# A change to a kernel

A Trainium2 kernel in raw Bass. Each change is traced through the code before it is run; then its result is given, and at the end why.

## The inputs

From the reference program:

~~~python
kernel_name = 'mk_prb_d1_jaxref_r4_2e98cc'
~~~

The reference program's inputs, by name, type and shape:

~~~text
L0_attn_x: float32 [4, 1024, 256]
L0_attn_Wq: float32 [256, 256]
L0_attn_bq: float32 [256]
L0_attn_Wk: float32 [256, 256]
L0_attn_bk: float32 [256]
L0_attn_Wv: float32 [256, 256]
L0_attn_bv: float32 [256]
L0_ffn_Wg: float32 [16, 256]
L0_ffn_We_gate: float32 [16, 128, 256]
L0_ffn_We_up: float32 [16, 128, 256]
L0_ffn_We_down: float32 [16, 256, 128]
L0_ffn_Ws_gate: float32 [512, 256]
L0_ffn_Ws_up: float32 [512, 256]
L0_ffn_Ws_down: float32 [256, 512]
L0_ffn_Wsg: float32 [1, 256]
~~~

## The kernel

This version passes the check below. Parts that the changes do not touch are left out, as marked.

~~~python
from contextlib import ExitStack
import numpy as np
import concourse.bass as bass
from concourse import mybir
F32 = mybir.dt.float32
F32R = mybir.dt.float32r
BF16 = mybir.dt.bfloat16
I32 = mybir.dt.int32
U32 = mybir.dt.uint32
ALU = mybir.AluOpType
ACT = mybir.ActivationFunctionType
X = mybir.AxisListType.X
P = 128
NB, NT, D = 4, 1024, 256
TILES = NB * NT // P
BT = NT // P
KD = D // P
NE, HID = 16, 128
SH = 512
SJ = SH // P
TOPK = 2
CT = 4
CHUNK = CT * P
NCH = TILES // CT
BLOCKS = TOPK * TILES + NE
PAIRS = BLOCKS // 2
RC = NE + 2
EPS = 1e-5
XR = 4
XF = 4
BANK = 512
HI, LO = 0, 1
PASSES = ((HI, HI), (HI, LO), (LO, HI))
def shape_constants():
    p = np.arange(P)
    col = np.arange(TILES * NE)
    j, e = p // NE, p % NE
    before = [(e[:, None] == col[None, :] % NE) & (P // NE * c + j[:, None] < col[None, :] // NE)
              for c in range(TILES * NE // P)]
    bf = np.concatenate([
        (p[:, None] < p[None, :]),
        np.ones((P, 2), bool),
        (e[:, None] == np.arange(NE)[None, :]),
        *before,
    ], axis=1).astype(np.float32)
    f = np.concatenate([
        np.eye(P, dtype=np.float32),
        np.tile(np.arange(NE, dtype=np.float32), (P, 1)),
        np.tile((np.arange(NE)[None, :] <= np.arange(NE)[:, None]).reshape(-1).astype(np.float32), (P, 1)),
        np.tile(np.arange(BLOCKS, dtype=np.float32), (P, 1)),
    ], axis=1)
    return f, bf
class Signal:
    def __init__(self, sem):
        self.sem, self.count = sem, 0
class Queue:
    def __init__(self):
        self.steps = []
    def __call__(self, waits, fn, signal=None, by=1):
        event = None
        if signal is not None:
            signal.count += by
            event = (signal, signal.count)
        self.steps.append(([w for w in waits if w is not None], fn, signal, by))
        return event
    def emit(self, engine):
        seen = {}
        for waits, fn, signal, by in self.steps:
            for s, value in waits:
                if seen.get(s, 0) < value:
                    engine.wait_ge(s.sem, value)
                    seen[s] = value
            ins = fn(engine)
            if signal is not None:
                ins.then_inc(signal.sem, by)
def build(nc, x, Wq, bq, Wk, bk, Wv, bv, Wg, We_gate, We_up, We_down, Ws_gate, Ws_up, Ws_down, Wsg,
          const_f, const_b, out):
    ctx = ExitStack()
    with ctx:
        top = [(nc.sbuf_base + 63) // 64 * 64]
        def region(nbytes):
            at = top[0]
            top[0] += (nbytes + 31) // 32 * 32
            assert top[0] <= nc.sbuf_usable_end, top[0]
            return at
        def at(name, off, shape, dt=F32):
            return nc.alloc_sbuf_tensor_at(name, shape, dt, offset=off)
        def own(name, shape, dt=F32):
            size = 4 if dt in (F32, F32R, I32, U32) else 2
            return at(name, region(size * int(np.prod(shape[1:]))), shape, dt)
        acc = own("acc", [P, TILES, D])
        EWC = 3 * D
        r_ew = region(NE * 2 * EWC * 4)
        r_w = region(24576)
        r_h = region(16384)
        r_xt = region(16384)
        r_xn = region(4096)
        r_st = region(6144)
# ... lines 99 to 101 left out
        stage_s = at("stage_s", r_h, [P, 3, 4 * D])
        xT = at("xT", r_xt, [P, 2, 2, KD, CHUNK], F32R)
        xn = at("xn", r_xn, [P, CT, D])
        stage_e = at("stage_e", r_st, [P, 2, 3 * D])
        xTf = at("xTf", r_ew + 4 * 2 * EWC * 4, [P, XF, BANK])
        xn_r = at("xn_r", r_ew + 6 * 2 * EWC * 4, [P, XF, 2, D])
        last_e = r_ew + (NE - 1) * 2 * EWC * 4
        cb_before = at("cb_before", last_e, [P, TILES * NE // P, TILES * NE], BF16)
# ... lines 110 to 112 left out
        top8 = at("top8", last_e3, [P, TILES, 8])
        idx8 = at("idx8", last_e3 + 1024, [P, TILES, 8], U32)
        hot = at("hot", last_e3 + 2048, [P, 3, TILES, NE], BF16)
        tot_b = at("tot_b", last_e3 + 5120, [P, TILES * NE // P, P], BF16)
        lg = at("lg", last_e3 - 2 * EWC * 4, [P, TILES, RC])
        blk_tmp = at("blk_tmp", last_e2, [P, BLOCKS, NE])
        xg = at("xg", r_xn, [P, XR, 2, D])
        xgT = at("xgT", r_xt, [P, 2, 2, 2 * KD * P], F32R)
        silg = at("silg", r_h, [P, 2, 2, HID])
        hg = at("hg", r_h + 2048, [P, 2, 2, HID])
        hgT = at("hgT", r_h + 4096, [P, 2, 2, 2 * P], F32R)
        yg = at("yg", r_h + 8192, [P, XR, 2, D])
        wqkv = at("wqkv", r_w, [P, 2, 3, KD, D], F32R)
        xbT = [at("xbT_hi", r_w + 12288, [P, KD, NT], F32R),
               at("xbT_lo", r_xt + 8192, [P, KD, NT], F32R)]
        xr = at("xr", r_w + 20480, [P, CT, D])
        qT = at("qT", r_ew, [P, 2, KD, NT], F32R)
        kT = at("kT", r_ew + 16384, [P, 2, 2, KD, NT], F32R)
        vv = at("vv", r_ew + 49152, [P, 2, 2, BT, D], F32R)
        pT = at("pT", r_ew + 81920, [P, 2, 2, NT], F32R)
        pr = at("pr", r_h, [P, 2, NT])
        vf = at("vf", r_h + 8192, [P, CT, D])
        ys = at("ys", r_xn, [P, 2, 2, D])
        cf = own("cf", [P, P + NE + NE * NE + BLOCKS])
        ident = cf[:, 0:P]
        iota_e = cf[:, P:P + NE]
        tri_e = cf[:, P + NE:P + NE + NE * NE]
        iota_b = cf[:, P + NE + NE * NE:]
        cb = own("cb", [P, P + 2 + NE], BF16)
        earlier = cb[:, 0:P]
        ones = cb[:, P:P + 1]
        same_e = cb[:, P + 2:P + 2 + NE]
        CB = P + 2 + NE
        router = own("router", [P, KD, RC])
        sil = own("sil", [P, 2, BANK])
        mv = own("mv", [P, TILES, 2])
        st6 = own("st6", [P, TILES, 6])
        var_q = own("var_q", [P, TILES])
        std0 = own("std0", [P, TILES])
        fetched = own("fetched", [P, 1])
        quot = own("quot", [P, TILES])
        negm = own("negm", [P, TILES])
        std1 = own("std1", [P, TILES])
        rstd = own("rstd", [P, TILES])
        ek = own("ek", [P, TOPK, TILES])
        gap = own("gap", [P, TILES])
        score = own("score", [P, 3, TILES])
        slotf = own("slotf", [P, TOPK, TILES])
        slot = own("slot", [P, TOPK, TILES], U32)
        nblk_i = own("nblk_i", [P, 2, NE], I32)
        nblk = own("nblk", [P, 3, NE])
        tri_tmp = slot_tmp
        blk_f = own("blk_f", [P, BLOCKS])
        blk_e = own("blk_e", [P, BLOCKS], I32)
        bqk = own("bqk", [P, 2, KD])
        bqs = own("bqs", [P, KD])
        bvb = own("bvb", [P, D])
        nmax = own("nmax", [P, 2])
        lsum = own("lsum", [P, 2])
        rsum = own("rsum", [P, 2])
        router_in = at("router_in", r_st, [P, D])
        stage_qkv = [at("stage_q", r_w + 20480, [P, KD, D]), at("stage_k", r_w + 22528, [P, KD, D]),
                     at("stage_v", r_xn + 2 * D * 4 * XR, [P, KD, D])]
        zero = at("zero", r_xt + 8192, [P, 2 * D * 2])
        ps = ctx.enter_context(nc.psum_tensor("ps", [P, 8, BANK], F32))
        xtab = nc.dram_tensor("xtab", (BLOCKS * P, D), F32, kind="Internal").ap()
        ytab = nc.dram_tensor("ytab", (BLOCKS * P, D), F32, kind="Internal").ap()
        def sig(name):
            return Signal(ctx.enter_context(nc.semaphore(name)))
        pe, act, dve, pool, sp = (Queue() for _ in range(5))
        x_t = x.rearrange("(i p) d -> p i d", p=P)
        out_t = out.rearrange("(i p) d -> p i d", p=P)
        s_cf, s_cb, s_ri = sig("const_f_loaded"), sig("const_b_loaded"), sig("router_loaded")
        s_x = [sig(f"x_loaded{c}") for c in range(NCH)]
        s_ss = [sig(f"shared_w_loaded{n}") for n in range(3)]
        s_bias = sig("bias_loaded")
        s_se = [sig(f"expert_w_loaded{n}") for n in range(2)]
        s_zero = sig("zero_made")
        s_zf = sig("table_zeroed")
        def load(q, dst, src, signal, waits=()):
            return q(waits, lambda e: e.dma_start(dst, src), signal, 16)
        def load_x(q, c):
            return load(q, acc[:, CT * c:CT * c + CT, :], x_t[:, CT * c:CT * c + CT, :], s_x[c])
        x_in = [load_x(sp, 0)]
        const_in = load(act, cf[:, :], const_f, s_cf)
        x_in += [load_x(act, 1)]
        x_in += [load_x(sp, c) for c in range(2, NCH)]
        router_zeroed = pool([], lambda e: e.memset(router_in[:, :], 0.0), sig("router_in_zeroed"))
        zero_made = pool([], lambda e: e.memset(zero[:, :], 0.0), s_zero)
        load(act, router_in[0:NE, :], Wg, s_ri, [router_zeroed])
        router_in_ev = load(act, router_in[NE:NE + 1, :], Wsg, s_ri)
        for n, w in enumerate((Ws_gate, Ws_up)):
            load(sp, stage_s[:, n, :].rearrange("p (r c) -> p r c", c=D),
                 w.rearrange("(r p) c -> p r c", p=P), s_ss[n])
        load(sp, stage_s[:, 2, :].rearrange("p (r c) -> p r c", c=SH),
             Ws_down.rearrange("(r p) c -> p r c", p=P), s_ss[2])
        load(sp, cb[:, :], const_b[:, 0:CB], s_cb)
        cb_in = load(sp, cb_before[:, :, :], const_b[:, CB:].rearrange("p (c n) -> p c n", n=TILES * NE), s_cb)
        for n, b in enumerate((bq, bk)):
            sp([], lambda e, n=n, b=b: e.dma_start(bqk[:, n, :], b.rearrange("(k p) -> p k", p=P),
                                                   allow_slow_non_contiguous=True), s_bias, 16)
        bias_in = load(sp, bvb[:, :], bass.AP(tensor=bv.tensor, offset=bv.offset, ap=[[0, P], [1, D]]), s_bias)
        def zero_table():
            zrows = 4 * P
            for n in range(BLOCKS * P // zrows):
                ev = load(sp, xtab[n * zrows:(n + 1) * zrows, :].rearrange("(p r) d -> p (r d)", p=P),
                          zero[:, :], s_zf, [zero_made])
            return ev
        a_hi, d_lo = sig("hi_written"), sig("lo_written")
        def split(src, hi, lo, waits, scale=None, bias=None, out_waits=()):
            if bias is not None:
                f = lambda e: e.activation(hi, src, ACT.Identity, bias=bias)
            elif scale is not None:
                f = lambda e: e.activation(hi, src, ACT.Copy, scale=scale)
            else:
                f = lambda e: e.activation(hi, src, ACT.Copy)
            hi_done = act([*waits, *out_waits], f, a_hi)
            hif = hi.bitcast(F32)
            if bias is not None:
                g = lambda e: e.scalar_tensor_tensor(out=lo, in0=src, scalar=bias, in1=hif,
                                                     op0=ALU.add, op1=ALU.subtract)
            elif scale is not None:
                g = lambda e: e.scalar_tensor_tensor(out=lo, in0=src, scalar=scale, in1=hif,
                                                     op0=ALU.mult, op1=ALU.subtract)
            else:
                g = lambda e: e.tensor_tensor(lo, src, hif, ALU.subtract)
            return dve([hi_done], g, d_lo)
        def product(dst, stationary, moving, waits, signal=None, steps=KD):
            n, total, ev = 0, steps * len(PASSES), None
            for k in range(steps):
                for a, b in PASSES:
                    last = n == total - 1
                    ev = pe(waits if n == 0 else [],
                            lambda e, a=a, b=b, k=k, n=n, last=last: e.matmul(
                                dst, stationary(a, k), moving(b, k), start=(n == 0), stop=last),
                            signal if last else None)
                    n += 1
            return ev
        def turn(dst, srcs, waits, signal):
            ev = None
            for n, s in enumerate(srcs):
                last = n == len(srcs) - 1
                ev = pe(waits if n == 0 else [],
                        lambda e, n=n, s=s: e.transpose(dst[:, n * P:(n + 1) * P], s, ident),
                        signal if last else None)
            return ev
        p_t = sig("transposed")
        t_free = [None] * 4
        t_banks = [0, 1, 2, 3]
        t_next = [0]
        def turn_bank():
            t_next[0] += 1
            return t_banks[t_next[0] % len(t_banks)]
        def turn_and_split(srcs, hi, lo, waits, scale=None, out_waits=()):
            b = turn_bank()
            n = len(srcs) * P
            ready = turn(ps[:, b, :], srcs, [*waits, t_free[b]], p_t)
            t_free[b] = split(ps[:, b, 0:n], hi, lo, [ready], scale=scale, out_waits=out_waits)
            return t_free[b]
        act([zero_made], lambda e: e.activation(fetched[:, :], zero[:, 0:1], ACT.Sqrt))
        p_r, a_r = sig("router_turned"), sig("router_copied")
        def turn_router():
            last = ps[:, 7, :]
            t = turn(last, [router_in[:, k * P:(k + 1) * P] for k in range(KD)], [const_in, router_in_ev], p_r)
            return act([t], lambda e: e.activation(
                router[:, :, :], last[:, 0:KD * P].rearrange("p (k n) -> p k n", k=KD)[:, :, 0:RC], ACT.Copy), a_r)
        d_st, d_mv, d_var, a_std = sig("stats"), sig("mean_var"), sig("var_eps"), sig("std")
        d_rec, d_std1, d_std2, d_rstd = sig("rec_std"), sig("std_a"), sig("std_b"), sig("rstd")
        d_xn, a_xn, d_negm = sig("normed"), sig("normed_a"), sig("neg_mean")
        rstd_ev, std_ev, negm_ev = [None] * NCH, [None] * NCH, [None] * NCH
        def stats(c):
            ts = slice(CT * c, CT * c + CT)
            for i in range(CT * c, CT * c + CT):
                s = dve([x_in[c]], lambda e, i=i: e.bn_stats(st6[:, i, :], acc[:, i, :]), d_st)
            for i in range(CT * c, CT * c + CT):
                m = dve([s], lambda e, i=i: e.bn_aggr(mv[:, i, :], st6[:, i, :]), d_mv)
            v = dve([m], lambda e: e.tensor_scalar(var_q[:, ts], mv[:, ts, 1], EPS, 0.25, ALU.add, ALU.mult), d_var)
            std_ev[c] = act([v], lambda e: e.activation(std0[:, ts], var_q[:, ts], ACT.Sqrt), a_std)
        def inverse_std(c):
            ts = slice(CT * c, CT * c + CT)
            r = dve([std_ev[c]], lambda e: e.reciprocal(quot[:, ts], std0[:, ts]), d_rec)
            r = dve([r], lambda e: e.tensor_tensor(quot[:, ts], quot[:, ts], var_q[:, ts], ALU.mult), d_std1)
            r = dve([r], lambda e: e.tensor_tensor(std1[:, ts], quot[:, ts], std0[:, ts], ALU.add), d_std2)
            rstd_ev[c] = dve([r], lambda e: e.reciprocal(rstd[:, ts], std1[:, ts]), d_rstd)
            negm_ev[c] = dve([rstd_ev[c]], lambda e: e.scalar_tensor_tensor(
                out=negm[:, ts], in0=mv[:, ts, 0], scalar=-1.0, in1=rstd[:, ts], op0=ALU.mult, op1=ALU.mult), d_negm)
        def norm(dst, src, i, waits, signal):
            return dve([rstd_ev[i // CT], *waits], lambda e: e.tensor_scalar(
                dst, src, mv[:, i, 0:1], rstd[:, i:i + 1], ALU.subtract, ALU.mult), signal)
        a_xf, p_lg, d_lg = sig("xTf_copied"), sig("logits"), sig("logits_copied")
        d_top, d_idx = sig("top_found"), sig("top_index_found")
        xn_free = [[] for _ in range(CT)]
        xnr_free = [None] * XF
        xf_free = [None] * XF
        xf_ready = {}
        QT = TILES // 4
        def tokens_turn(g):
            r, b = g % XF, turn_bank()
            i, j = 2 * g, 2 * g + 1
            by_v = norm(xn_r[:, r, 0, :], acc[:, i, :], i, [xnr_free[r]], d_xn)
            by_a = act([negm_ev[j // CT], xnr_free[r]], lambda e: e.activation(
                xn_r[:, r, 1, :], acc[:, j, :], ACT.Identity, bias=negm[:, j:j + 1], scale=rstd[:, j:j + 1]), a_xn)
            ready = turn(ps[:, b, :], [xn_r[:, r, n, k * P:(k + 1) * P] for n in range(2) for k in range(KD)],
                         [by_v, by_a, t_free[b]], p_t)
            xnr_free[r] = ready
            xf_ready[g] = act([ready, xf_free[r]], lambda e: e.activation(xTf[:, r, :], ps[:, b, :], ACT.Copy), a_xf)
            t_free[b] = xf_ready[g]
        def logits(g):
            r = g % XF
            for n, i in enumerate((2 * g, 2 * g + 1)):
                q = i // QT
                dst = ps[:, 4 + q, (i % QT) * RC:(i % QT + 1) * RC]
                for k in range(KD):
                    src = xTf[:, r, (n * KD + k) * P:(n * KD + k + 1) * P]
                    ev = pe([xf_ready[g], router_ready], lambda e, dst=dst, src=src, k=k: e.matmul(
                        dst, src, router[:, k, :], start=(k == 0), stop=(k == KD - 1)),
                        p_lg if (n, k) == (1, KD - 1) else None)
            xf_free[r] = ev
            return ev
        def best_experts(q, done):
            cp = dve([done], lambda e: e.tensor_copy(
                lg[:, q * QT:(q + 1) * QT, :], ps[:, 4 + q, 0:QT * RC].rearrange("p (t n) -> p t n", n=RC)), d_lg)
            for i in range(q * QT, (q + 1) * QT):
                m = dve([cp], lambda e, i=i: e.max(top8[:, i, :], lg[:, i, 0:NE]), d_top)
            for i in range(q * QT, (q + 1) * QT):
                n = dve([m], lambda e, i=i: e.max_index(idx8[:, i, :], top8[:, i, :], lg[:, i, 0:NE]), d_idx)
            return n
        def shared_weights(n):
            if n < 2 * KD:
                w, k = divmod(n, KD)
                srcs = [stage_s[:, w, r * D + k * P:r * D + (k + 1) * P] for r in range(SJ)]
            else:
                w = 2
                srcs = [stage_s[:, 2, r * SH + k * P:r * SH + (k + 1) * P]
                        for k in (2 * (n - 2 * KD), 2 * (n - 2 * KD) + 1) for r in range(KD)]
            cols = slice(n * BANK, (n + 1) * BANK)
            return turn_and_split(srcs, sw[:, HI, cols], sw[:, LO, cols], [const_in, (s_ss[w], 16)])
        stage_free = [None, None]
        ew_loaded, ew_ready = [None] * NE, [None] * NE
        def expert_load(x_):
            r = x_ % 2
            load(sp, stage_e[:, r, 0:D], We_gate[x_], s_se[r], [stage_free[r]])
            load(sp, stage_e[:, r, D:2 * D], We_up[x_], s_se[r])
            ew_loaded[x_] = load(sp, stage_e[:, r, 2 * D:3 * D].rearrange("p (r h) -> p r h", h=HID),
                                 We_down[x_].rearrange("(r p) h -> p r h", p=P), s_se[r])
        def expert_turn(x_, out_waits=()):
            r = x_ % 2
            srcs = [stage_e[:, r, n * D + k * P:n * D + (k + 1) * P] for k in range(KD) for n in range(2)]
            turn_and_split(srcs, ew[:, x_, HI, 0:2 * D], ew[:, x_, LO, 0:2 * D], [ew_loaded[x_]], out_waits=out_waits)
            srcs = [stage_e[:, r, 2 * D + n * P:2 * D + (n + 1) * P] for n in range(2)]
            ew_ready[x_] = turn_and_split(srcs, ew[:, x_, HI, 2 * D:], ew[:, x_, LO, 2 * D:], [], out_waits=out_waits)
            stage_free[r] = (p_t, p_t.count)
            if x_ + 2 < NE:
                expert_load(x_ + 2)
        stats(0)
        stats(1)
        inverse_std(0)
        for g in range(TILES // 2 + 1):
            if g < TILES // 2:
                tokens_turn(g)
                if g == 0:
                    router_ready = turn_router()
                    stage_free[:] = [router_ready] * 2
                    expert_load(0)
                    expert_load(1)
                    table_zeroed = zero_table()
                if g % 2 == 0 and g // 2 + 2 < NCH:
                    stats(g // 2 + 2)
                if g % 2 == 1 and g // 2 + 1 < NCH:
                    inverse_std(g // 2 + 1)
            if 8 <= g < 14:
                sw_all = shared_weights(g - 8)
            if g > 0:
                done = logits(g - 1)
                if 2 * g % QT == 0 and g < TILES // 2:
                    best_experts(2 * g // QT - 1, done)
        t_banks[:] = [0, 1]
        d_small = sig("routing_step")
        p_small = sig("routing_product")
        def small(waits, fn):
            last = (d_small, d_small.count) if d_small.count else None
            return dve([*waits, last], fn, d_small)
        def chosen():
            for k in range(TOPK):
                b = small([lg_ready], lambda e, k=k: e.tensor_copy(ek[:, k, :], idx8[:, :, k]))
            g = small([], lambda e: e.tensor_tensor(gap[:, :], top8[:, :, 0], top8[:, :, 1], ALU.subtract))
            for k in range(TOPK):
                c = small([b], lambda e, k=k: e.tensor_tensor(
                    hot[:, k, :, :], iota_e.unsqueeze(1).to_broadcast([P, TILES, NE]),
                    ek[:, k, :].unsqueeze(2).to_broadcast([P, TILES, NE]), ALU.is_equal))
            both = small([c], lambda e: e.tensor_tensor(hot[:, 2, :, :], hot[:, 0, :, :], hot[:, 1, :, :], ALU.add))
            a_sc = sig("scores")
            act([g], lambda e: e.activation(score[:, 0, :], gap[:, :], ACT.Sigmoid))
            act([], lambda e: e.activation(score[:, 1, :], gap[:, :], ACT.Sigmoid, scale=-1.0))
            scores_ready = act([lg_ready], lambda e: e.activation(score[:, 2, :], lg[:, :, NE], ACT.Sigmoid), a_sc)
            return both, scores_ready
        def ranks(both):
            per = P // NE
            for n in range(TILES // per):
                t = pe([both, cb_in], lambda e, n=n: e.matmul(
                    ps[:, 7, n:n + 1], hot[:, 2, n * per:(n + 1) * per, :], ones, start=True, stop=True),
                    p_small if n == TILES // per - 1 else None)
            tb = small([t], lambda e: e.tensor_copy(
                tot_b[:, :, :], ps[:, 7, 0:TILES // per].unsqueeze(2).to_broadcast([P, TILES // per, P])))
            pe([], lambda e: e.matmul(ps[:, 6, :], earlier, hot[:, 2, :, :], start=True, stop=False))
            for n in range(TILES // per):
                r = pe([tb], lambda e, n=n: e.matmul(ps[:, 6, :], tot_b[:, n, :], cb_before[:, n, :],
                                                     start=False, stop=(n == TILES // per - 1)))
            for n in range(TILES // per):
                r = pe([tb], lambda e, n=n: e.matmul(ps[:, 7, 16:16 + NE], tot_b[:, n, :], same_e,
                                                     start=(n == 0), stop=(n == TILES // per - 1)),
                       p_small if n == TILES // per - 1 else None)
            return r
        def slots(r):
            a = small([r], lambda e: e.tensor_scalar(nblk_i[:, 0, :], ps[:, 7, 16:16 + NE], float(P - 1), None, ALU.add))
            a = small([a], lambda e: e.tensor_scalar(nblk_i[:, 1, :], nblk_i[:, 0, :], 7, None, ALU.logical_shift_right))
            nb = small([a], lambda e: e.tensor_copy(nblk[:, 0, :], nblk_i[:, 1, :]))
            tt = slot_tmp[:, 0:NE, :]
            a = small([nb], lambda e: e.tensor_tensor(
                tt, tri_e.rearrange("p (a b) -> p a b", b=NE),
                nblk[:, 0, :].unsqueeze(1).to_broadcast([P, NE, NE]), ALU.mult))
            a = small([a], lambda e: e.tensor_reduce(nblk[:, 1, :], tt, X, ALU.add))
            a = small([a], lambda e: e.tensor_tensor(nblk[:, 2, :], nblk[:, 1, :], nblk[:, 0, :], ALU.subtract))
            s = small([a], lambda e: e.scalar_tensor_tensor(
                out=slot_tmp[:, :, :], in0=nblk[:, 2, :].unsqueeze(1).to_broadcast([P, TILES, NE]), scalar=float(P),
                in1=ps[:, 6, :].rearrange("p (t n) -> p t n", n=NE), op0=ALU.mult, op1=ALU.add))
            blk2 = blk_tmp[:, 0:TILES, :]
            for k in range(TOPK):
                m = small([s], lambda e, k=k: e.tensor_tensor(blk2, slot_tmp[:, :, :], hot[:, k, :, :], ALU.mult))
                m = small([m], lambda e, k=k: e.tensor_reduce(slotf[:, k, :], blk2, X, ALU.add))
            slots_ready = small([m], lambda e: e.tensor_copy(slot[:, :, :], slotf[:, :, :]))
            m = small([a, m], lambda e: e.tensor_tensor(
                blk_tmp[:, :, :], nblk[:, 1, :].unsqueeze(1).to_broadcast([P, BLOCKS, NE]),
                iota_b.unsqueeze(2).to_broadcast([P, BLOCKS, NE]), ALU.is_le))
            m = small([m], lambda e: e.tensor_reduce(blk_f[:, :], blk_tmp[:, :, :], X, ALU.add))
            blk_ready = small([m], lambda e: e.tensor_scalar(blk_e[:, :], blk_f[:, :], float(NE - 1), None, ALU.min))
            return slots_ready, blk_ready
        xT_ready = [None] * NCH
        xT_free = [None, table_zeroed]
        s_sc = [sig(f"scattered{n}") for n in range(CT)]
        def tokens_normed(c):
            for n in range(CT):
                i = CT * c + n
                normed = norm(xn[:, n, :], acc[:, i, :], i, xn_free[n], d_xn)
            return normed
        def tokens_in(c, normed):
            for k in range(KD):
                xT_ready[c] = turn_and_split(
                    [xn[:, n, k * P:(k + 1) * P] for n in range(CT)],
                    xT[:, c % 2, HI, k, :], xT[:, c % 2, LO, k, :], [normed],
                    out_waits=[xT_free[c % 2]])
            for n in range(CT):
                xn_free[n] = [(p_t, p_t.count)]
        def scatter(c, normed):
            for n in range(CT):
                i = CT * c + n
                for k in range(TOPK):
                    ev = pool([slots_ready, table_zeroed, normed], lambda e, i=i, n=n, k=k: e.indirect_dma_start(
                        out=xtab, out_offset=bass.IndirectOffsetOnAxis(ap=slot[:, k, i:i + 1], axis=0),
                        in_=xn[:, n, :], in_offset=None, bounds_check=BLOCKS * P - 1, oob_is_err=True),
                        s_sc[n], 16)
                xn_free[n].append(ev)
        p_g, p_u, a_sil, d_h, p_d, d_sh = (sig(n) for n in (
            "gate", "up", "silu", "hidden", "shared_down", "shared_added"))
        a_hh, d_hl = sig("hidden_hi"), sig("hidden_lo")
        h_free = [None, None]
        h_ready = [None] * SJ
        hT_free = [sw_all]
        turns = [0]
        def gate_up(c, j):
            r = turns[0] % 2
            turns[0] += 1
            bg, bu = 2 + 2 * r, 3 + 2 * r
            gcol = lambda b, k: sw[:, b, k * SH + j * P:k * SH + (j + 1) * P]
            ucol = lambda b, k: sw[:, b, (KD + k) * SH + j * P:(KD + k) * SH + (j + 1) * P]
            mov = lambda b, k: xT[:, c % 2, b, k, :]
            gate = product(ps[:, bg, :], gcol, mov, [xT_ready[c], sw_all, gu_free[r]], p_g)
            up = product(ps[:, bu, :], ucol, mov, [], p_u)
            if j == SJ - 1:
                xT_free[c % 2] = up
            s = act([gate, h_free[r]], lambda e: e.activation(sil[:, r, :], ps[:, bg, :], ACT.Silu), a_sil)
            h = dve([s, up], lambda e: e.tensor_tensor(sil[:, r, :], sil[:, r, :], ps[:, bu, :], ALU.mult), d_h)
            gu_free[r] = h
            return j, r, h
        def hidden(j, r, h):
            hi = act([h, hT_free[0]], lambda e: e.activation(hT[:, HI, j, :], sil[:, r, :], ACT.Copy), a_hh)
            h_ready[j] = dve([hi], lambda e: e.tensor_tensor(
                hT[:, LO, j, :], sil[:, r, :], hT[:, HI, j, :].bitcast(F32), ALU.subtract), d_hl)
            h_free[r] = h_ready[j]
        def down(c):
            for n in range(CT):
                b = 6 + n // 2
                st = lambda a, j, n=n: hT[:, a, j, n * P:(n + 1) * P]
                mo = lambda a, j: sw[:, a, 2 * KD * SH + j * D:2 * KD * SH + (j + 1) * D]
                done = product(ps[:, b, (n % 2) * D:(n % 2 + 1) * D], st, mo,
                               [h_ready[SJ - 1], down_free[n // 2]] if n % 2 == 0 else [], p_d, steps=SJ)
                if n % 2:
                    for m in (n - 1, n):
                        i = CT * c + m
                        down_free[n // 2] = dve(
                            [done, scores_ready, xT_ready[c]], lambda e, i=i, m=m, b=b: e.scalar_tensor_tensor(
                                out=acc[:, i, :], in0=ps[:, b, (m % 2) * D:(m % 2 + 1) * D],
                                scalar=score[:, 2, i:i + 1], in1=acc[:, i, :], op0=ALU.mult, op1=ALU.add), d_sh)
            hT_free[0] = done
        gu_free = [t_free[3], (d_lg, d_lg.count)]
        normed = tokens_normed(0)
        tokens_in(0, normed)
        lg_ready = best_experts(3, done)
        both, scores_ready = chosen()
        held = [gate_up(0, 0)]
        ranked = ranks(both)
        slots_ready, blk_ready = slots(ranked)
        down_free = [slots_ready, blk_ready]
        scatter(0, normed)
        late = list(range(NE))
        for c in range(NCH):
            for j in range(SJ):
                if (c, j) != (0, 0):
                    held.append(gate_up(c, j))
                if j == (0 if c else 2) and c + 1 < NCH:
                    normed = tokens_normed(c + 1)
                if j == 1 and c > 0:
                    down(c - 1)
                if j >= 1:
                    for h in held:
                        hidden(*h)
                    held = []
                if j == (1 if c else 3) and c + 1 < NCH:
                    tokens_in(c + 1, normed)
                    scatter(c + 1, normed)
                if j in (2, 3) and late:
                    x_ = late.pop(0)
                    expert_turn(x_, [blk_ready, scores_ready])
        all_scattered = [(s, s.count) for s in s_sc]
        s_xg = [sig(f"block_loaded{n}") for n in range(XR)]
        s_yg = [sig(f"block_stored{n}") for n in range(XR)]
        p_bt, p_bg, p_bh, p_by = (sig(n) for n in ("blk_turned", "blk_gate_up", "blk_h_turned", "blk_down"))
        a_bs, d_bh = sig("blk_silu"), sig("blk_hidden")
        q_by = [sig("blk_copied_v"), sig("blk_copied_a")]
        bt_free = list(t_free)
        xg_free = [(p_t, p_t.count)] * XR
        xgT_ready, h_done, hgT_ready = [None] * PAIRS, [None] * PAIRS, [None] * PAIRS
        xgT_free = [(p_u, p_u.count)] * 2
        ew_all = ew_ready[NE - 1]
        expert_of = {}
        def blk_load(b):
            q = b % XR
            return load(sp, xg[:, q, :, :], xtab[b * 2 * P:(b + 1) * 2 * P, :].rearrange("(n p) d -> p n d", p=P),
                        s_xg[q], [*all_scattered, xg_free[q]])
        def blk_turn(b, loaded):
            r, q = b % 2, b % XR
            t = turn(ps[:, r, :], [xg[:, q, n, k * P:(k + 1) * P] for n in range(2) for k in range(KD)],
                     [loaded, bt_free[r]], p_bt)
            xg_free[q] = t
            bt_free[r] = split(ps[:, r, :], xgT[:, r, HI, :], xgT[:, r, LO, :], [t], out_waits=[xgT_free[r]])
            xgT_ready[b] = bt_free[r]
        def read_experts(e, b):
            _, values = nc.values_load_multi_w_load_instructions(
                blk_e[0:1, 2 * b:2 * b + 4], engines=[mybir.EngineType.PE], min_val=0, max_val=NE - 1,
                skip_runtime_bounds_check_because="the chip clamps each block's expert to the last one")
            for n, value in enumerate(values):
                expert_of[2 * b + n] = value
        def weights(b, n, part, c0, width):
            return ew[:, bass.ds(expert_of[2 * b + n], 1), part, c0:c0 + width].rearrange("p a c -> p (a c)")
        def blk_gate_up(b):
            r = b % 2
            if b % 2 == 0:
                pe([blk_ready], lambda e: read_experts(e, b))
            for n in range(2):
                for q, (k, (a, w)) in enumerate([(k, pw) for k in range(KD) for pw in PASSES]):
                    last = q == KD * len(PASSES) - 1
                    done = pe([xgT_ready[b], ew_all, bg_free[r]], lambda e, n=n, k=k, a=a, w=w, q=q, last=last: e.matmul(
                        ps[:, 2 + r, n * D:(n + 1) * D], xgT[:, r, a, (n * KD + k) * P:(n * KD + k + 1) * P],
                        weights(b, n, w, k * 2 * HID, 2 * HID), start=(q == 0), stop=last), p_bg if last else None)
            xgT_free[r] = done
            gu = ps[:, 2 + r, :].rearrange("p (n c) -> p n c", n=2)
            s = act([done, silg_free[r]], lambda e: e.activation(silg[:, r, :, :], gu[:, :, 0:HID], ACT.Silu), a_bs)
            h = dve([s, hg_free[r]], lambda e: e.tensor_tensor(
                hg[:, r, :, :], silg[:, r, :, :], gu[:, :, HID:2 * HID], ALU.mult), d_bh)
            silg_free[r] = bg_free[r] = h_done[b] = h
        def blk_hidden(b):
            r = b % 2
            t = turn(ps[:, 4 + r, :], [hg[:, r, n, :] for n in range(2)], [h_done[b], bh_free[r]], p_bh)
            hg_free[r] = t
            bh_free[r] = split(ps[:, 4 + r, 0:2 * P], hgT[:, r, HI, :], hgT[:, r, LO, :], [t], out_waits=[hgT_free[r]])
            hgT_ready[b] = bh_free[r]
# ... lines 599 to 614 left out
        SCALE = float(D) ** -0.5
# ... lines 616 to 623 left out
        def attention_weights(n):
            b, ld = n % 2, wqkv_in[n]
            t = turn(ps[:, b, :], [stage_qkv[n][:, r, k * P:(k + 1) * P] for k in range(KD) for r in range(KD)],
                     [ld, bt_free[b]], p_bt)
            w_ready[n] = bt_free[b] = split(
                ps[:, b, :], wqkv[:, HI, n, :, :].rearrange("p k d -> p (k d)"),
                wqkv[:, LO, n, :, :].rearrange("p k d -> p (k d)"), [t], scale=SCALE if n == 0 else None)
            if n == 1:
                xr_free.append(t)
        def batch_load(b, u):
            i = b * BT + u * CT
            batch["loaded"] = load(sp, xr[:, :, :], x_t[:, i:i + CT, :], s_xr, xr_free)
        def batch_norm(b, u):
            for n in range(CT):
                batch["normed"] = norm(xr[:, n, :], xr[:, n, :], b * BT + u * CT + n, [batch["loaded"]], d_xr)
        def batch_tokens(b, u, banks, free):
            normed = batch["normed"]
            cols = slice(u * CHUNK, (u + 1) * CHUNK)
            evs = []
            for k in range(KD):
                t = turn(ps[:, banks[k], :], [xr[:, n, k * P:(k + 1) * P] for n in range(CT)],
                         [normed, *free[k]], p_xr)
                evs.append(split(ps[:, banks[k], :], xbT[HI][:, k, cols], xbT[LO][:, k, cols], [t],
                                 out_waits=batch["xbT_free"]))
            xr_free[:] = [t]
            batch["xbT_ready"] = evs[-1]
            return evs
        def first_tokens(u):
            bt_free[:] = batch_tokens(0, u, (0, 1), [[bt_free[0]], [bt_free[1]]])
# ... lines 653 to 685 left out
        ring = [0]
# ... lines 687 to 689 left out
        def ring_slot():
            r = ring[0] % 2
            ring[0] += 1
            return r, 2 * r
# ... lines 694 to 729 left out
        def unit(b, u):
            if u < 2:
                r, b0 = ring_slot()
                ring_free[r] = batch_tokens(b, u, (b0, b0 + 1), [ring_free[r], ring_free[r]])[-1:]
            else:
                heads(b, u)
# ... lines 736 to 774 left out
        def weigh(n):
            b, w = n // BT, n % 2
            done = product(ps[:, 6 + w, 0:D], lambda a, k: pT[:, w, a, k * P:(k + 1) * P],
                           lambda a, k: vv[:, b % 2, a, k, :], [pT_ready[n], v_ready[b], z_free[w]], p_pv, steps=BT)
            pv_done[n] = done
            z_free[w] = dve([done, rs_done[n], shared_done], lambda e: e.scalar_tensor_tensor(
                out=acc[:, n, :], in0=ps[:, 6 + w, 0:D], scalar=rsum[:, w:w + 1], in1=acc[:, n, :],
                op0=ALU.mult, op1=ALU.add), d_z)
            return z_free[w]
# ... lines 784 to 787 left out
        def gather(i):
            r = i % 2
            for k in range(TOPK):
                ev = pool([*y_stored, ys_free[r]], lambda e, k=k: e.indirect_dma_start(
                    out=ys[:, r, k, :], out_offset=None, in_=ytab,
                    in_offset=bass.IndirectOffsetOnAxis(ap=slot[:, k, i:i + 1], axis=0),
                    bounds_check=BLOCKS * P - 1, oob_is_err=True), s_ga[r], 16)
            return ev
        def finish(i, rows, added):
            r = i % 2
            for k in range(TOPK):
                added = dve([rows, added], lambda e, k=k: e.scalar_tensor_tensor(
                    out=acc[:, i, :], in0=ys[:, r, k, :], scalar=score[:, k, i:i + 1], in1=acc[:, i, :],
                    op0=ALU.mult, op1=ALU.add), d_moe)
            ys_free[r] = added
            return load(sp, out_t[:, i, :], acc[:, i, :], s_out, [added])
# ... lines 804 to 836 left out
_INS = ["L0_attn_x", "L0_attn_Wq", "L0_attn_bq", "L0_attn_Wk", "L0_attn_bk", "L0_attn_Wv", "L0_attn_bv",
        "L0_ffn_Wg", "L0_ffn_We_gate", "L0_ffn_We_up", "L0_ffn_We_down", "L0_ffn_Ws_gate", "L0_ffn_Ws_up",
        "L0_ffn_Ws_down", "L0_ffn_Wsg"]
def kernel(**inputs):
# ... lines 841 to 847 left out
    cf, cb = shape_constants()
    given += [("const_f", cf), ("const_b", cb.astype(ml_dtypes.bfloat16))]
    for name, a in given:
        arrays[f"in_{name}"] = a
        args.append(nc.dram_tensor(f"in_{name}", a.shape, mybir.dt.from_np(a.dtype), kind="ExternalInput").ap())
    args.append(nc.dram_tensor("out_0", (NB * NT, D), F32, kind="ExternalOutput").ap())
# ... lines 854 to 857 left out
~~~

## The check

Each version is built for the chip and then run in the instruction-level simulator with its race detector on. The run must end, and the outputs must be finite and agree with the reference within bounds. A version can fail by a data race, a semaphore race, a deadlock, NaN or inf, wrong values, a read of memory that it has not written, or a refusal by the build. The simulator fills memory that was never written with NaN and refuses most reads of bytes that still belong to an earlier tile.

## Change 1, to the kernel above

~~~diff
--- before.py
+++ after.py
@@ -48,6 +48,8 @@
         np.tile(np.arange(NE, dtype=np.float32), (P, 1)),
         np.tile((np.arange(NE)[None, :] <= np.arange(NE)[:, None]).reshape(-1).astype(np.float32), (P, 1)),
         np.tile(np.arange(BLOCKS, dtype=np.float32), (P, 1)),
+        (p[:, None] - P).astype(np.float32),
+        (p[:, None] + (BLOCKS + np.arange(NE)[None, :]) * P).astype(np.float32),
     ], axis=1)
     return f, bf
 class Signal:
@@ -133,11 +135,13 @@
         pr = at("pr", r_h, [P, 2, NT])
         vf = at("vf", r_h + 8192, [P, CT, D])
         ys = at("ys", r_xn, [P, 2, 2, D])
-        cf = own("cf", [P, P + NE + NE * NE + BLOCKS])
+        cf = own("cf", [P, P + NE + NE * NE + BLOCKS + 1 + NE])
         ident = cf[:, 0:P]
         iota_e = cf[:, P:P + NE]
         tri_e = cf[:, P + NE:P + NE + NE * NE]
-        iota_b = cf[:, P + NE + NE * NE:]
+        iota_b = cf[:, P + NE + NE * NE:P + NE + NE * NE + BLOCKS]
+        p_minus_p = cf[:, P + NE + NE * NE + BLOCKS:P + NE + NE * NE + BLOCKS + 1]
+        nowhere = cf[:, P + NE + NE * NE + BLOCKS + 1:]
         cb = own("cb", [P, P + 2 + NE], BF16)
         earlier = cb[:, 0:P]
         ones = cb[:, P:P + 1]
@@ -162,6 +166,8 @@
         nblk_i = own("nblk_i", [P, 2, NE], I32)
         nblk = own("nblk", [P, 3, NE])
         tri_tmp = slot_tmp
+        pad_tmp = own("pad_tmp", [P, 2, NE])
+        pad = own("pad", [P, NE], U32)
         blk_f = own("blk_f", [P, BLOCKS])
         blk_e = own("blk_e", [P, BLOCKS], I32)
         bqk = own("bqk", [P, 2, KD])
@@ -173,9 +179,10 @@
         router_in = at("router_in", r_st, [P, D])
         stage_qkv = [at("stage_q", r_w + 20480, [P, KD, D]), at("stage_k", r_w + 22528, [P, KD, D]),
                      at("stage_v", r_xn + 2 * D * 4 * XR, [P, KD, D])]
-        zero = at("zero", r_xt + 8192, [P, 2 * D * 2])
+        zero = own("zero", [P, D])
+        print("left", nc.sbuf_usable_end - top[0])
         ps = ctx.enter_context(nc.psum_tensor("ps", [P, 8, BANK], F32))
-        xtab = nc.dram_tensor("xtab", (BLOCKS * P, D), F32, kind="Internal").ap()
+        xtab = nc.dram_tensor("xtab", ((BLOCKS + NE) * P, D), F32, kind="Internal").ap()
         ytab = nc.dram_tensor("ytab", (BLOCKS * P, D), F32, kind="Internal").ap()
         def sig(name):
             return Signal(ctx.enter_context(nc.semaphore(name)))
@@ -212,12 +219,9 @@
             sp([], lambda e, n=n, b=b: e.dma_start(bqk[:, n, :], b.rearrange("(k p) -> p k", p=P),
                                                    allow_slow_non_contiguous=True), s_bias, 16)
         bias_in = load(sp, bvb[:, :], bass.AP(tensor=bv.tensor, offset=bv.offset, ap=[[0, P], [1, D]]), s_bias)
-        def zero_table():
-            zrows = 4 * P
-            for n in range(BLOCKS * P // zrows):
-                ev = load(sp, xtab[n * zrows:(n + 1) * zrows, :].rearrange("(p r) d -> p (r d)", p=P),
-                          zero[:, :], s_zf, [zero_made])
-            return ev
+        def zero_rest():
+            rest = xtab[TOPK * TILES * P:BLOCKS * P, :].rearrange("(p r) d -> p r d", p=P)
+            return load(sp, rest, zero[:, :].unsqueeze(1).to_broadcast([P, BLOCKS - TOPK * TILES, D]), s_zf, [zero_made])
         a_hi, d_lo = sig("hi_written"), sig("lo_written")
         def split(src, hi, lo, waits, scale=None, bias=None, out_waits=()):
             if bias is not None:
@@ -306,14 +310,17 @@
         xf_free = [None] * XF
         xf_ready = {}
         QT = TILES // 4
-        def tokens_turn(g):
-            r, b = g % XF, turn_bank()
-            i, j = 2 * g, 2 * g + 1
+        pair_normed = {}
+        def pair_norm(g):
+            r, i, j = g % XF, 2 * g, 2 * g + 1
             by_v = norm(xn_r[:, r, 0, :], acc[:, i, :], i, [xnr_free[r]], d_xn)
             by_a = act([negm_ev[j // CT], xnr_free[r]], lambda e: e.activation(
                 xn_r[:, r, 1, :], acc[:, j, :], ACT.Identity, bias=negm[:, j:j + 1], scale=rstd[:, j:j + 1]), a_xn)
+            pair_normed[g] = [by_v, by_a]
+        def pair_turn(g):
+            r, b = g % XF, turn_bank()
             ready = turn(ps[:, b, :], [xn_r[:, r, n, k * P:(k + 1) * P] for n in range(2) for k in range(KD)],
-                         [by_v, by_a, t_free[b]], p_t)
+                         [*pair_normed[g], t_free[b]], p_t)
             xnr_free[r] = ready
             xf_ready[g] = act([ready, xf_free[r]], lambda e: e.activation(xTf[:, r, :], ps[:, b, :], ACT.Copy), a_xf)
             t_free[b] = xf_ready[g]
@@ -367,19 +374,24 @@
         stats(0)
         stats(1)
         inverse_std(0)
+        pair_norm(0)
+        pair_norm(1)
+        inverse_std(1)
         for g in range(TILES // 2 + 1):
             if g < TILES // 2:
-                tokens_turn(g)
+                if g + 2 < TILES // 2:
+                    pair_norm(g + 2)
+                pair_turn(g)
                 if g == 0:
                     router_ready = turn_router()
                     stage_free[:] = [router_ready] * 2
                     expert_load(0)
                     expert_load(1)
-                    table_zeroed = zero_table()
+                    table_zeroed = zero_rest()
                 if g % 2 == 0 and g // 2 + 2 < NCH:
                     stats(g // 2 + 2)
-                if g % 2 == 1 and g // 2 + 1 < NCH:
-                    inverse_std(g // 2 + 1)
+                if g % 2 == 1 and g // 2 + 2 < NCH:
+                    inverse_std(g // 2 + 2)
             if 8 <= g < 14:
                 sw_all = shared_weights(g - 8)
             if g > 0:
@@ -441,37 +453,59 @@
                 m = small([s], lambda e, k=k: e.tensor_tensor(blk2, slot_tmp[:, :, :], hot[:, k, :, :], ALU.mult))
                 m = small([m], lambda e, k=k: e.tensor_reduce(slotf[:, k, :], blk2, X, ALU.add))
             slots_ready = small([m], lambda e: e.tensor_copy(slot[:, :, :], slotf[:, :, :]))
-            m = small([a, m], lambda e: e.tensor_tensor(
+            t = small([], lambda e: e.scalar_tensor_tensor(
+                out=pad_tmp[:, 0, :], in0=nblk[:, 0, :], scalar=-float(P), in1=ps[:, 7, 16:16 + NE],
+                op0=ALU.mult, op1=ALU.add))
+            t = small([], lambda e: e.tensor_scalar(pad_tmp[:, 0, :], pad_tmp[:, 0, :], p_minus_p, None, ALU.is_le))
+            t = small([], lambda e: e.tensor_scalar(
+                pad_tmp[:, 1, :], nblk[:, 1, :], float(P), p_minus_p, ALU.mult, ALU.add))
+            t = small([], lambda e: e.tensor_tensor(pad_tmp[:, 1, :], pad_tmp[:, 1, :], nowhere, ALU.subtract))
+            t = small([], lambda e: e.tensor_tensor(pad_tmp[:, 0, :], pad_tmp[:, 0, :], pad_tmp[:, 1, :], ALU.mult))
+            pad_ready = small([], lambda e: e.tensor_tensor(pad[:, :], pad_tmp[:, 0, :], nowhere, ALU.add))
+            return slots_ready, pad_ready
+        def experts_of_blocks():
+            m = small([], lambda e: e.tensor_tensor(
                 blk_tmp[:, :, :], nblk[:, 1, :].unsqueeze(1).to_broadcast([P, BLOCKS, NE]),
                 iota_b.unsqueeze(2).to_broadcast([P, BLOCKS, NE]), ALU.is_le))
             m = small([m], lambda e: e.tensor_reduce(blk_f[:, :], blk_tmp[:, :, :], X, ALU.add))
             blk_ready = small([m], lambda e: e.tensor_scalar(blk_e[:, :], blk_f[:, :], float(NE - 1), None, ALU.min))
-            return slots_ready, blk_ready
+            return blk_ready
         xT_ready = [None] * NCH
-        xT_free = [None, table_zeroed]
-        s_sc = [sig(f"scattered{n}") for n in range(CT)]
+        xT_free = [None, None]
+        s_sc = [[sig(f"scattered{n}") for n in range(CT)], [sig(f"scattered_second{n}") for n in range(CT)]]
+        s_pad = sig("zeros_scattered")
+        xn_second = xn_r[:, 0:CT // 2, :, :].rearrange("p a b d -> p (a b) d")
         def tokens_normed(c):
+            dst, free = (xn_second, [xnr_free[0], xnr_free[1]]) if c == 1 else (xn, [])
             for n in range(CT):
                 i = CT * c + n
-                normed = norm(xn[:, n, :], acc[:, i, :], i, xn_free[n], d_xn)
+                normed = norm(dst[:, n, :], acc[:, i, :], i, free or xn_free[n], d_xn)
             return normed
         def tokens_in(c, normed):
+            src = xn_second if c == 1 else xn
             for k in range(KD):
                 xT_ready[c] = turn_and_split(
-                    [xn[:, n, k * P:(k + 1) * P] for n in range(CT)],
+                    [src[:, n, k * P:(k + 1) * P] for n in range(CT)],
                     xT[:, c % 2, HI, k, :], xT[:, c % 2, LO, k, :], [normed],
                     out_waits=[xT_free[c % 2]])
-            for n in range(CT):
-                xn_free[n] = [(p_t, p_t.count)]
+            if c != 1:
+                for n in range(CT):
+                    xn_free[n] = [(p_t, p_t.count)]
         def scatter(c, normed):
+            src = xn_second if c == 1 else xn
             for n in range(CT):
                 i = CT * c + n
                 for k in range(TOPK):
                     ev = pool([slots_ready, table_zeroed, normed], lambda e, i=i, n=n, k=k: e.indirect_dma_start(
                         out=xtab, out_offset=bass.IndirectOffsetOnAxis(ap=slot[:, k, i:i + 1], axis=0),
-                        in_=xn[:, n, :], in_offset=None, bounds_check=BLOCKS * P - 1, oob_is_err=True),
-                        s_sc[n], 16)
-                xn_free[n].append(ev)
+                        in_=src[:, n, :], in_offset=None, bounds_check=BLOCKS * P - 1, oob_is_err=True),
+                        s_sc[c == 1][n], 16)
+                if c != 1:
+                    xn_free[n].append(ev)
+        def scatter_zeros(x_):
+            pool([pad_ready], lambda e: e.indirect_dma_start(
+                out=xtab, out_offset=bass.IndirectOffsetOnAxis(ap=pad[:, x_:x_ + 1], axis=0),
+                in_=zero[:, :], in_offset=None, bounds_check=(BLOCKS + NE) * P - 1, oob_is_err=True), s_pad, 16)
         p_g, p_u, a_sil, d_h, p_d, d_sh = (sig(n) for n in (
             "gate", "up", "silu", "hidden", "shared_down", "shared_added"))
         a_hh, d_hl = sig("hidden_hi"), sig("hidden_lo")
@@ -521,29 +555,36 @@
         both, scores_ready = chosen()
         held = [gate_up(0, 0)]
         ranked = ranks(both)
-        slots_ready, blk_ready = slots(ranked)
-        down_free = [slots_ready, blk_ready]
+        slots_ready, pad_ready = slots(ranked)
+        down_free = [slots_ready, pad_ready]
         scatter(0, normed)
         late = list(range(NE))
+        second_scattered = []
         for c in range(NCH):
             for j in range(SJ):
                 if (c, j) != (0, 0):
                     held.append(gate_up(c, j))
-                if j == (0 if c else 2) and c + 1 < NCH:
+                if j == 0 and c + 1 < NCH:
                     normed = tokens_normed(c + 1)
                 if j == 1 and c > 0:
                     down(c - 1)
+                if (c, j) == (2, 2):
+                    second_scattered = [(s, s.count) for s in s_sc[1]]
                 if j >= 1:
                     for h in held:
                         hidden(*h)
                     held = []
-                if j == (1 if c else 3) and c + 1 < NCH:
+                if j == 1 and c + 1 < NCH:
                     tokens_in(c + 1, normed)
                     scatter(c + 1, normed)
-                if j in (2, 3) and late:
-                    x_ = late.pop(0)
-                    expert_turn(x_, [blk_ready, scores_ready])
-        all_scattered = [(s, s.count) for s in s_sc]
+                    if c < CT:
+                        for x_ in range(c * NE // CT, (c + 1) * NE // CT):
+                            scatter_zeros(x_)
+                if (c, j) == (0, 2):
+                    blk_ready = experts_of_blocks()
+                if j in (2, 3):
+                    expert_turn(late.pop(0), [blk_ready, scores_ready, *second_scattered])
+        all_scattered = [(s, s.count) for s in (*s_sc[0], *s_sc[1], s_pad)]
         s_xg = [sig(f"block_loaded{n}") for n in range(XR)]
         s_yg = [sig(f"block_stored{n}") for n in range(XR)]
         p_bt, p_bg, p_bh, p_by = (sig(n) for n in ("blk_turned", "blk_gate_up", "blk_h_turned", "blk_down"))
~~~

### Trace

1. Hunks in order.
   - `shape_constants`: appends `p - P` (1 column) and `p + (BLOCKS + e) * P` (NE columns).
   - `cf` widens by 17 columns; `iota_b` is bounded; `p_minus_p` and `nowhere` are new views.
   - New `pad_tmp` and `pad`. `zero` moves out of `r_xt + 8192` to its own [P, 256]. A print. `xtab` grows by NE blocks.
   - `zero_rest` replaces `zero_table`.
   - `tokens_turn` is split into `pair_norm` (two pairs ahead) and `pair_turn`; `inverse_std` runs one chunk earlier.
   - `slots` gains six pad steps that read PSUM bank 7; the block table moves to `experts_of_blocks`.
   - Chunk 1 uses `xn_second`, which lies in `xn_r`; `s_sc` is doubled; `s_pad` and `scatter_zeros` are new.
   - The main loop is reordered, `expert_turn` gets `second_scattered`, and `all_scattered` widens.

2. Space, in bytes per partition. TILES = 32, BLOCKS = 80. Regions: 32768 + 98304 + 24576 + 16384 + 16384 + 4096 + 6144 = 198656. Small ones: cf 497*4 = 1988, rounded 2016; cb 320; router 160; sil 4096; mv 256; st6 768; the seven std-type buffers 800; ek to slot 1280; nblk pair 320; pads 192; blk pair 640; biases 1088; nmax, lsum, rsum 96; zero 1024. The total is 211712. The Trainium skill gives about 208 KiB usable, 212992, which leaves about 1280 less the base. The printed allocations fit unless the base is large; the base is not shown.

3. Does the column order match? `f` has 128 + 16 + 256 + 80 + 1 + 16 = 497 columns, and the views start at 0, 128, 144, 400, 480, 481. They match. The DRAM argument takes `a.shape`, and `load(act, cf[:, :], const_f, s_cf)` fills the whole buffer. DVE reads the new columns after PE, which waited on `const_in` before its transposes. Closed.

4. Normalization pipeline. Before the loop: `pair_norm(0)`, `pair_norm(1)` need `rstd_ev[0]`, set by `inverse_std(0)`; then `inverse_std(1)`. At g=0, `pair_norm(2)` takes tiles 4 and 5, chunk 1: available. At g=1, `pair_norm(3)` is chunk 1, then `inverse_std(2)`, whose `stats(2)` came at g=0. At g=2, `pair_norm(4)` is chunk 2: available. At g=12, `pair_norm(14)` is chunk 7; `inverse_std(7)` came at g=11 and `stats(7)` at g=10. No `None` event is used.

5. Is an `xn_r` slot overwritten early? `pair_norm(g+2)` writes slot (g+2)%4, last read by `pair_turn(g-2)`, which set `xnr_free[r] = ready` two trips before. At g=2, slot 0 waits for turn 0; at g=13, slot 3 waits for turn 11. Each wait names an earlier PE step, and that step waits only on earlier ACT and DVE work. There is no overwrite and no cycle. The number of `turn_bank()` calls is unchanged.

6. `xn_second` is slots 0 and 1, 4096 bytes inside expert 6. Last readers are turns 12 and 13, and `tokens_normed(1)` waits on `[xnr_free[0], xnr_free[1]]`. Those turns waited on the ACT halves too. Its readers are `tokens_in(1)` on PE and `scatter(1)`.
   When is expert 6 written? Pops give experts 0,1 at c=0, 2,3 at c=1, 4,5 at c=2, 6,7 at c=3. `second_scattered` is set at (2, 2), with 32 on each `s_sc[1][n]`. ACT therefore waits before expert 6's hi, and lo waits for hi. PE's reads precede expert 6's transposes in queue order, and the Trainium skill says matmuls complete in program order. The 16 pops exactly empty `late`.

7. xT half 1 had `table_zeroed` as guard because `zero` lived there. `zero = own(...)` removes that tenant, so `xT_free = [None, None]` leaves no printed reader behind. Lines 99-101 and 110-112 are left out; `slot_tmp` is defined among them. DVE uses of it all precede `tokens_normed(1)`, on which `tokens_in(1)` waits.

8. Pad arithmetic. `ps[:, 7, 16:16+NE]` holds the count per expert on every partition, since `tot_b` is broadcast over its columns. Count - 128*nblk lies in -127..0. For count 200: nblk 2, value -56; `-56 <= p - 128` holds for p >= 72, that is 56 rows. Row = 128*cumulative + p - 128, the last 56 rows of its last block: correct. For count 0 or 256: `0 <= p - 128` is never true. The mask blends to `nowhere`, at most 127 + 95*128 = 12287 = `(BLOCKS + NE) * P - 1`. All values are exact in fp32, as U32 too. The STT has one PSUM input. `tensor_scalar` mixes an immediate and a [P,1] operand, both fp32; the Trainium skill's scalar rules admit each form. Every step is chained by `small`.

9. Bank 7 is now read later. Its next writer is `down(0)` at c=1 for n=2, waiting on `down_free[1] = pad_ready`. Bank 6 waits on `slots_ready`, past its read. Meanwhile `gate_up` writes banks 2 to 5 only. No collision follows.

10. Is every `xtab` row that is read written? Token rows total 8192; pad rows complete every used block. Used blocks are contiguous from 0 and number at least 64, and `zero_rest` covers rows 8192 to 10239: [128, 16, 256] from a broadcast source, a form a source may repeat. So all 10240 rows read by `blk_load` are finite.

11. `scatter_zeros` waits only on `pad_ready`. Can it race `zero_rest` on rows above 8192, or the memset of `zero`? `scatter(0, normed)` is earlier on Pool and waits on `table_zeroed` there; `wait_ge` blocks that sequencer before any later issue. `zero_rest` itself waited on `zero_made`. So both are ordered. Against token scatters the rows are disjoint, and nowhere rows are distinct over e and p.

12. Semaphores. `s_zf` now ends at 16, from one DMA. `scatter_zeros` runs 4 per c for c=0..3, so `s_pad` is 256, waited only at its total. `s_sc[0][n]` collects 32 per chunk; chunk 2's scatters wait for `tokens_normed(2)`, which waited for chunk 0's 32, so increments of two chunks do not mix. `s_sc[1][n]` has one chunk. `blk_load` waits for all nine.

13. Reordered loop: at (0, 0) DVE does `tokens_normed(1)` after `slots`; at (0, 1) PE turns it and Pool scatters. At (1, 0) `tokens_normed(2)` waits for `xn_free` from chunk 0: the p_t value and the scatter, both earlier. `experts_of_blocks()` at (0, 2) precedes the first `expert_turn`, so `blk_ready` exists, and being the last small step it covers pad and slot work before experts 12 to 15 are written. No circular wait appears.

14. Weighing: no printed line leads to a fault. The riskiest new access is the zero scatter into rows `zero_rest` also writes, closed by `scatter`'s earlier wait on `table_zeroed` in Pool's queue. Residual doubts are the roughly 1.2 KiB margin and the left-out lines. The forecast is a pass.

Verdict before the run: it passes the check (chance of passing: 84 in 100).

### Result

The version passed the check.

## Why change 1 passed

A near version failed with a data race:

~~~text
RaceCondition: Single-core race (core 0)
WRITE(xtab) without proper synchronization with prior op WRITE(xtab) that updates zeros_scattered to 16, but this WRITE only waited on zeros_scattered >= 0. Both are SDMA packets (numbered per (queue, engine) ring, over the whole run, in the order their producers registered them): prior is packet #16 on SWDGE queue 0 (qPoolDynamic) engine 0; current is packet #17 on SWDGE queue 0 (qPoolDynamic) engine 0: same ring (engine 0), but no packet from #16 up to (not including) #17 carries DMB or WB, and a bit on the later packet itself orders nothing before it. Remedy: DMB or WB on the earlier packet [cut]
[cut]
~~~

From that version to this one:

~~~diff
--- before.py
+++ after.py
@@ -50,5 +50,5 @@
         np.tile(np.arange(BLOCKS, dtype=np.float32), (P, 1)),
         (p[:, None] - P).astype(np.float32),
-        (p[:, None] + BLOCKS * P).astype(np.float32),
+        (p[:, None] + (BLOCKS + np.arange(NE)[None, :]) * P).astype(np.float32),
     ], axis=1)
     return f, bf
@@ -136,5 +136,5 @@
         vf = at("vf", r_h + 8192, [P, CT, D])
         ys = at("ys", r_xn, [P, 2, 2, D])
-        cf = own("cf", [P, P + NE + NE * NE + BLOCKS + 2])
+        cf = own("cf", [P, P + NE + NE * NE + BLOCKS + 1 + NE])
         ident = cf[:, 0:P]
         iota_e = cf[:, P:P + NE]
@@ -183,5 +183,5 @@
         print("left", nc.sbuf_usable_end - top[0])
         ps = ctx.enter_context(nc.psum_tensor("ps", [P, 8, BANK], F32))
-        xtab = nc.dram_tensor("xtab", ((BLOCKS + 1) * P, D), F32, kind="Internal").ap()
+        xtab = nc.dram_tensor("xtab", ((BLOCKS + NE) * P, D), F32, kind="Internal").ap()
         ytab = nc.dram_tensor("ytab", (BLOCKS * P, D), F32, kind="Internal").ap()
         def sig(name):
@@ -459,7 +459,8 @@
             t = small([], lambda e: e.tensor_scalar(pad_tmp[:, 0, :], pad_tmp[:, 0, :], p_minus_p, None, ALU.is_le))
             t = small([], lambda e: e.tensor_scalar(
-                pad_tmp[:, 1, :], nblk[:, 1, :], float(P), -float((BLOCKS + 1) * P), ALU.mult, ALU.add))
+                pad_tmp[:, 1, :], nblk[:, 1, :], float(P), p_minus_p, ALU.mult, ALU.add))
+            t = small([], lambda e: e.tensor_tensor(pad_tmp[:, 1, :], pad_tmp[:, 1, :], nowhere, ALU.subtract))
             t = small([], lambda e: e.tensor_tensor(pad_tmp[:, 0, :], pad_tmp[:, 0, :], pad_tmp[:, 1, :], ALU.mult))
-            pad_ready = small([], lambda e: e.tensor_scalar(pad[:, :], pad_tmp[:, 0, :], nowhere, None, ALU.add))
+            pad_ready = small([], lambda e: e.tensor_tensor(pad[:, :], pad_tmp[:, 0, :], nowhere, ALU.add))
             return slots_ready, pad_ready
         def experts_of_blocks():
@@ -505,5 +506,5 @@
             pool([pad_ready], lambda e: e.indirect_dma_start(
                 out=xtab, out_offset=bass.IndirectOffsetOnAxis(ap=pad[:, x_:x_ + 1], axis=0),
-                in_=zero[:, :], in_offset=None, bounds_check=(BLOCKS + 1) * P - 1, oob_is_err=True), s_pad, 16)
+                in_=zero[:, :], in_offset=None, bounds_check=(BLOCKS + NE) * P - 1, oob_is_err=True), s_pad, 16)
         p_g, p_u, a_sil, d_h, p_d, d_sh = (sig(n) for n in (
             "gate", "up", "silu", "hidden", "shared_down", "shared_added"))
~~~

The easiest place to break was the dump target for rows that need no zeroing. The sixteen `scatter_zeros` calls wait only on `[pad_ready]`, and `s_pad` is read only in the total in `all_scattered`, so no two successive ones are ordered.

Expert e's real pad rows lie in its own last block. All other partitions take `nowhere`. Partition 0 always does, because count minus 128 times blocks is at least -127 and `p_minus_p` there is -128. The line that keeps it right is `(p[:, None] + (BLOCKS + np.arange(NE)[None, :]) * P)`: expert e dumps into block 80 + e, rows 10240 to 12287 overall, held by `((BLOCKS + NE) * P, D)`.

In the near version `nowhere` was the single column `p + BLOCKS * P`, so all sixteen scatters wrote row 10240 through partition 0. Its message reports WRITE(xtab) after WRITE(xtab) with `zeros_scattered >= 0` waited; the pair is likely two successive `scatter_zeros`.

The rule comes from the message and the DMA page: the same ring alone does not order two writes; a DMB or WB bit on the earlier packet, which the message names, or a wait on the first DMA's semaphore, which the page names, does. `blk_load` reads only rows below 10240, so on a chip that collision likely harms nothing (not run).

The trace in hindsight. The forecast was right. Step 11 decided it, with "nowhere rows are distinct over e and p"; steps 8 and 12 give the matching bound 12287 and total 256. Step 14 ranks the overlap with `zero_rest` above the dump rows, where the near version actually broke.

Step 1 is loose: of its six pad steps only the first reads PSUM bank 7. One clause of step 3 is false: "PE, which waited on `const_in` before its transposes". `pair_turn(0)` waits on `[*pair_normed[g], t_free[b]]` and is queued before `turn_router`, the first `const_in` wait. The pad columns are read long after that wait, so the close survives.

The space sum recounts to 211712; the pass settles the base doubt in step 2. Steps 7 and 13 leaned on left-out placements of `slot_tmp` and the scratch near the last experts.

To carry over. When several indirect scatters without waits between them send masked rows to a dump area, check that every scatter has its own dump rows, and that the table and bounds check grow with them.
